# A change to a kernel

A Trainium2 kernel in Tile for eight cores. Each change is traced through the code before it is run; then its result is given, and at the end why.

## The inputs

From the reference program:

~~~python
kernel_name = 'mk_adj_preln_d2_adj_256_86b661'
~~~

The reference program's inputs, by name, type and shape, before any split over the cores:

~~~text
x: bfloat16 [3327, 256]
adj: bfloat16 [3327, 3327]
L0_gnn_weight: bfloat16 [256, 256]
L0_gnn_weight_u: bfloat16 [4, 64, 1]
L0_gnn_weight_v: bfloat16 [4, 64, 1]
L0_gnn_bias: bfloat16 [1, 256]
L0_gnn_proj_w: bfloat16 [256, 256]
L0_gnn_proj_b: bfloat16 [256]
L1_gnn_W1: bfloat16 [64, 256]
L1_gnn_W2: bfloat16 [64, 64]
L1_gnn_W3: bfloat16 [64, 256]
L1_gnn_U1: bfloat16 [2, 256, 256]
L1_gnn_U2: bfloat16 [2, 256, 256]
L1_gnn_ln_g: bfloat16 [256]
L1_gnn_ln_b: bfloat16 [256]
~~~

## The kernel

This version passes the check below.

~~~python
import math
import concourse.bass as bass
import concourse.tile as tile
from concourse import mybir
from concourse.masks import make_identity
BF = mybir.dt.bfloat16
F32 = mybir.dt.float32
A = mybir.AluOpType
AF = mybir.ActivationFunctionType
AX = mybir.AxisListType
N = 3327
NP = 3328
OWN = 416
D = 256
GRP = [list(range(8))]
NBIS = 10
WLOG = math.log(10.0 * N) + 0.02
def input_shard_spec():
    return {}
def rows(it):
    return 128 if it < 3 else 32
def cols(it):
    return slice(it * 128, it * 128 + rows(it))
def kernel(tc, ins, outs):
    nc = tc.nc
    v, s, g, pe, sp = nc.vector, nc.scalar, nc.gpsimd, nc.tensor, nc.sync
    out = outs[0]
    pid = sp.partition_id()
    off = nc.s_assert_within(
        pid * OWN - ((pid + 1) >> 3), 0, N - OWN,
        skip_runtime_bounds_check_because="pid is in 0..7",
    )
    with (
        tc.tile_pool(name="const", bufs=1) as cp,
        tc.tile_pool(name="work", bufs=2) as wp,
        tc.tile_pool(name="ps", bufs=1, space=bass.MemoryType.PSUM) as pp,
    ):
        def big(name):
            return pp.tile([128, 2, 512], F32, name=name, tag="big", bufs=3)
        def tp(name):
            return pp.tile([128, 1024], BF, name=name, tag="tp", bufs=2)
        x_sb = cp.tile([128, 4, D], BF, name="x_sb")
        adjR = cp.tile([128, 3, NP], BF, name="adjR", tag="bigbuf", bufs=1)
        adjS = cp.tile([32, NP], BF, name="adjS", tag="smallbuf", bufs=1)
        adjT = cp.tile([128, 26, OWN], BF, name="adjT")
        sp.dma_start(out=x_sb[:, 0:3, :], in_=ins["x"][bass.ds(off, 384), :].rearrange("(a p) d -> p a d", p=128))
        sp.dma_start(out=x_sb[0:32, 3, :], in_=ins["x"][bass.ds(off + 384, 32), :])
        W = cp.tile([128, 2, D + 4], BF, name="W")
        s.dma_start(out=W[:, :, 0:D], in_=ins["L0_gnn_weight"][:, :].rearrange("(c p) d -> p c d", p=128))
        uvb = cp.tile([128, 2, D], BF, name="uvb")
        g.dma_start(out=uvb[:, 0, :], in_=ins["L0_gnn_weight_u"][:, :, :].rearrange("h o a -> (a h o)").partition_broadcast(128))
        g.dma_start(out=uvb[:, 1, :], in_=ins["L0_gnn_weight_v"][:, :, :].rearrange("h o a -> (a h o)").partition_broadcast(128))
        for a in range(3):
            sp.dma_start(out=adjR[:, a, 0:2912], in_=ins["adj"][bass.ds(off + a * 128, 128), 0:2912])
            sp.dma_start(out=adjR[:, a, 2913:NP], in_=ins["adj"][bass.ds(off + a * 128, 128), 2912:N])
        sp.dma_start(out=adjS[:, 0:2912], in_=ins["adj"][bass.ds(off + 384, 32), 0:2912])
        sp.dma_start(out=adjS[:, 2913:NP], in_=ins["adj"][bass.ds(off + 384, 32), 2912:N])
        v.memset(adjR[:, :, 2912:2913], 0.0)
        v.memset(adjS[:, 2912:2913], 0.0)
        wst = cp.tile([128, 5, 2, D], BF, name="wst", tag="wst")
        s.dma_start(out=wst[:, 0], in_=ins["L0_gnn_proj_w"][:, :].rearrange("(c p) d -> p c d", p=128))
        for n in range(2):
            s.dma_start(out=wst[:, 1 + n], in_=ins["L1_gnn_U1"][n].rearrange("(c p) d -> p c d", p=128))
            s.dma_start(out=wst[:, 3 + n], in_=ins["L1_gnn_U2"][n].rearrange("(c p) d -> p c d", p=128))
        w123 = cp.tile([64, D + D + 64], BF, name="w123")
        g.dma_start(out=w123[:, 0:D], in_=ins["L1_gnn_W1"][:, :])
        g.dma_start(out=w123[:, D:2 * D], in_=ins["L1_gnn_W3"][:, :])
        g.dma_start(out=w123[:, 2 * D:], in_=ins["L1_gnn_W2"][:, :])
        brow = cp.tile([1, 2, D], BF, name="brow")
        g.dma_start(out=brow[:, 0, :], in_=ins["L0_gnn_bias"][:, :])
        g.dma_start(out=brow[:, 1, :], in_=ins["L0_gnn_proj_b"][:].unsqueeze(0))
        lnb = cp.tile([128, 2, D], BF, name="lnb")
        g.dma_start(out=lnb[:, 0, :], in_=ins["L1_gnn_ln_g"][:].partition_broadcast(128))
        g.dma_start(out=lnb[:, 1, :], in_=ins["L1_gnn_ln_b"][:].partition_broadcast(128))
        ident = cp.tile([128, 128], BF, name="ident")
        make_identity(nc, ident[:])
        ones1 = cp.tile([1, 128], BF, name="ones1")
        v.memset(ones1[:], 1.0)
        mhalf = cp.tile([128, 4], F32, name="mhalf")
        v.memset(mhalf[:], -0.5)
        def layernorm_stats(src, it, nm):
            r = rows(it)
            st = wp.tile([128, 6], F32, name="st" + nm, tag="st", bufs=4)
            mv = wp.tile([128, 4], F32, name="mv" + nm, tag="mv", bufs=4)
            v.bn_stats(st[:r], src)
            v.bn_aggr(mv[:r, 0:2], st[:r])
            v.tensor_scalar(mv[:r, 1:2], mv[:r, 1:2], 1e-5, None, op0=A.add)
            g.tensor_tensor(mv[:r, 2:3], mv[:r, 1:2], mhalf[:r, 0:1], op=A.pow)
            v.scalar_tensor_tensor(mv[:r, 3:4], mv[:r, 0:1], -1.0, mv[:r, 2:3], op0=A.mult, op1=A.mult)
            return mv[:r, 2:3], mv[:r, 3:4]
        def transpose_rows(src, nm):
            ps = tp("tp" + nm)
            pv = ps[:, 0:832].rearrange("p (c n) -> p c n", c=2)
            for it in range(4):
                r = rows(it)
                for c in range(2):
                    pe.transpose(pv[:, c, cols(it)], src[:r, it, c * 128:c * 128 + 128], ident[:r, :r])
            dst = cp.tile([128, 2, OWN], BF, name="T" + nm)
            s.copy(dst[:], pv)
            return dst
        h0 = cp.tile([128, 4, D], BF, name="h0")
        for it in range(4):
            r = rows(it)
            rstd, nmr = layernorm_stats(x_sb[:r, it, :], it, "l1_%d" % it)
            s.activation(h0[:r, it, :], x_sb[:r, it, :], AF.Relu, bias=nmr, scale=rstd)
        h0T = transpose_rows(h0, "h0")
        wtmp = cp.tile([128, 2, 2, D], BF, name="wtmp")
        wuv = cp.tile([128, 2, 2, 4], F32, name="wuv")
        for k in range(2):
            v.tensor_tensor(wtmp[:, k], W[:, :, 0:D], uvb[:, k, :].unsqueeze(1).broadcast_to([128, 2, D]), op=A.mult)
            v.tensor_reduce(wuv[:, k], wtmp[:, k].rearrange("p c (h o) -> p c h o", h=4), axis=AX.X, op=A.add)
        v.tensor_copy(W[:, :, D:D + 4], wuv[:, 0])
        wvB = cp.tile([128, 2, 4, 128], BF, name="wvB")
        v.tensor_copy(wvB[:], wuv[:, 1].unsqueeze(3).broadcast_to([128, 2, 4, 128]))
        pay1 = cp.tile([128, 4, 268], BF, name="pay1")
        for it in range(4):
            r = rows(it)
            ps = big("sup%d" % it)
            for c in range(2):
                pe.matmul(ps[:r, 0, 0:D + 4], lhsT=h0T[:, c, cols(it)], rhs=W[:, c, :], start=(c == 0), stop=(c == 1))
            up = wp.tile([128, 4], F32, name="up%d" % it, tag="up", bufs=4)
            s.activation(up[:r], ps[:r, 0, D:D + 4], AF.Exp, scale=0.2)
            wf = wp.tile([128, 4], F32, name="wf%d" % it, tag="wf", bufs=4)
            s.activation(wf[:r], ps[:r, 0, D:D + 4], AF.Exp, scale=0.8)
            v.tensor_copy(pay1[:r, it, 260:264], wf[:r])
            v.tensor_tensor(pay1[:r, it, 264:268], wf[:r], pay1[:r, it, 260:264], op=A.subtract)
            pv = pay1[:r, it, 0:260].rearrange("p (h o) -> p h o", h=4)
            v.tensor_tensor(pv[:, :, 0:64], ps[:r, 0, 0:D].rearrange("p (h o) -> p h o", h=4),
                            up[:r].unsqueeze(2).broadcast_to([r, 4, 64]), op=A.mult)
            v.tensor_copy(pv[:, :, 64:65], up[:r].unsqueeze(2))
        def gather(parts, dst, src, F, cc, sem):
            i1 = cc.remote_dma_broadcast_einops(
                dst[:, 0:24, :].rearrange("p (r a) f -> p r a f", r=8), src[:, 0:3, :],
                remote_sem=sem, repeat="R p a f -> S p R a f")
            i2 = cc.remote_dma_broadcast_einops(
                dst[:, 24:26, :], src[0:32, 3, :], remote_sem=sem,
                repeat="R (u p) f -> S (R p) u f", sizes={"u": 2, "p": 16})
            return i1 + i2
        g1 = cp.tile([128, 26, 268], BF, name="g1", tag="gA")
        with tc.collective(replica_groups=GRP, shared_outs=[g1[:]], sems=1) as cc:
            inc = gather(None, g1, pay1, 268, cc, cc.sems[0])
            cc.wait_inc(cc.sems[0], inc, acquire=[g1[:]])
        rbc = cp.tile([128, 4, OWN], BF, name="rbc")
        for h in range(4):
            ps = big("f2_%d" % h)
            for c in range(2):
                pe.matmul(ps[:, 0, 0:OWN], lhsT=wvB[:, c, h, :], rhs=h0T[:, c, :], start=(c == 0), stop=(c == 1))
            s.activation(rbc[:, h, :], ps[:, 0, 0:OWN], AF.Exp, scale=0.8)
        def transpose_cols(R3, R1, dst, evac, nat=None):
            def src(jt, it):
                S = R3[:, it, :] if it < 3 else R1[:, :]
                if nat is None:
                    return S[:, jt * 128:jt * 128 + 128]
                if jt < 24:
                    st = (jt // 3) * OWN + (jt % 3) * 128
                    return S[:, st:st + 128]
                return nat[:rows(it), it, jt - 24, :]
            for jp in range(13):
                ps = tp("tj")
                pv = ps[:, 0:832].rearrange("p (b n) -> p b n", b=2)
                for b in range(2):
                    for it in range(4):
                        r = rows(it)
                        pe.transpose(pv[:, b, cols(it)], src(jp * 2 + b, it), ident[:r, :r])
                evac(dst[:, 2 * jp:2 * jp + 2, :], pv)
        cnt = [0]
        def evac_mix(o, i):
            cnt[0] += 1
            if cnt[0] % 2:
                v.tensor_copy(o, i)
            else:
                s.copy(o, i)
        adjX = cp.tile([128, 4, 2, 128], BF, name="adjX")
        for it in range(4):
            r = rows(it)
            S = adjR[:, it, :] if it < 3 else adjS[:, :]
            for u in range(2):
                g.tensor_copy(adjX[:r, it, u, :].rearrange("p (r l) -> p r l", r=8),
                              S.rearrange("p (r l) -> p r l", r=8)[:, :, 384 + 16 * u:400 + 16 * u])
        transpose_cols(adjR, adjS, adjT, evac_mix, adjX)
        base = cp.tile([128, 4, D], F32, name="base")
        wT = cp.tile([128, 5, 2, D], BF, name="wT")
        for m in range(5):
            ps = tp("wt%d" % m)
            for ci in range(2):
                for co in range(2):
                    pe.transpose(ps[:, ci * 256 + co * 128:ci * 256 + co * 128 + 128], wst[:, m, co, ci * 128:ci * 128 + 128], ident[:])
            s.copy(wT[:, m], ps[:, 0:512].rearrange("p (c d) -> p c d", c=2))
        wqk = cp.tile([128, 2, 2, 64], BF, name="wqk")
        w2t = cp.tile([64, 64], BF, name="w2t")
        ps = tp("w3t")
        for c in range(2):
            pe.transpose(ps[:, c * 64:c * 64 + 64], w123[:, D + c * 128:D + c * 128 + 128], ident[:64, :64])
        pe.transpose(ps[:64, 128:192], w123[:, 2 * D:], ident[:64, :64])
        v.tensor_copy(wqk[:, 1], ps[:, 0:128].rearrange("p (c e) -> p c e", c=2))
        v.tensor_copy(w2t[:], ps[:64, 128:192])
        ps = big("wq")
        for c in range(2):
            pe.matmul(ps[:, c, 0:64], lhsT=w123[:, c * 128:c * 128 + 128], rhs=w2t[:], start=True, stop=True)
        v.tensor_copy(wqk[:, 0], ps[:, :, 0:64])
        for it in range(4):
            r = rows(it)
            ps = big("pj%d" % it)
            for c in range(2):
                pe.matmul(ps[:r, 0, 0:D], lhsT=h0T[:, c, cols(it)], rhs=wT[:, 0, c, :], start=(c == 0), stop=False)
            for c in range(2):
                pe.matmul(ps[:r, 0, 0:D], lhsT=ones1[:, 0:r], rhs=brow[:, c, :], start=False, stop=(c == 1))
            v.tensor_tensor(base[:r, it, :], ps[:r, 0, 0:D], x_sb[:r, it, :], op=A.add)
        accs = [big("acc0"), big("acc1")]
        wall = cp.tile([128, 26, 4], F32, name="wall")
        v.tensor_tensor(wall[:], g1[:, :, 260:264], g1[:, :, 264:268], op=A.add)
        def acc(it):
            return accs[it // 2][:rows(it), it % 2, :]
        for jt in range(26):
            E = wp.tile([128, 4, OWN], BF, name="E", tag="E", bufs=3)
            for h in range(4):
                v.tensor_scalar(E[:, h, :], rbc[:, h, :], wall[:, jt, h:h + 1], 1.0, op0=A.mult, op1=A.max)
            v.tensor_tensor(E[:], E[:], adjT[:, jt, :].unsqueeze(1).broadcast_to([128, 4, OWN]), op=A.mult)
            for it in range(4):
                for h in range(4):
                    pe.matmul(acc(it)[:, h * 65:h * 65 + 65], lhsT=E[:, h, cols(it)], rhs=g1[:, jt, h * 65:h * 65 + 65],
                              start=(jt == 0 and h == 0), stop=(jt == 25), skip_group_check=True)
        x1 = cp.tile([128, 4, D], F32, name="x1")
        h2 = cp.tile([128, 4, 258], BF, name="h2")
        v.memset(h2[:, :, 256:258], 1.0)
        for it in range(4):
            r = rows(it)
            av = acc(it)[:, 0:260].rearrange("p (h o) -> p h o", h=4)
            rec = wp.tile([128, 4], F32, name="rec", tag="rec", bufs=4)
            v.reciprocal(rec[:r], av[:, :, 64:65].rearrange("p h o -> p (h o)"))
            xv = x1[:r, it, :].rearrange("p (h o) -> p h o", h=4)
            v.tensor_tensor(xv, av[:, :, 0:64], rec[:r].unsqueeze(2).broadcast_to([r, 4, 64]), op=A.mult)
            v.tensor_tensor(x1[:r, it, :], x1[:r, it, :], base[:r, it, :], op=A.add)
            rstd, nmr = layernorm_stats(x1[:r, it, :], it, "l2_%d" % it)
            s.activation(h2[:r, it, 0:D], x1[:r, it, :], AF.Relu, bias=nmr, scale=rstd)
        def project_qk(XT, nm):
            res = []
            for k in (1, 0):
                ps = big("qk" + nm)
                for c in range(2):
                    pe.matmul(ps[:64, 0, 0:OWN], lhsT=wqk[:, c, k, :] if False else wqk[:, k, c, :], rhs=XT[:, c, :], start=(c == 0), stop=(c == 1))
                t = cp.tile([64, OWN], BF, name="qk%d%s" % (k, nm))
                v.tensor_copy(t[:], ps[:64, 0, 0:OWN])
                res.append(t)
            return res
        def search(P, S1, Z):
            T = wp.tile([128, 4], F32, name="T", tag="T")
            tlo = wp.tile([128, 4], F32, name="tlo", tag="tlo")
            tm = wp.tile([128, 4], F32, name="tm", tag="tm")
            S = wp.tile([128, 4], F32, name="S", tag="S")
            dd = wp.tile([128, 4], F32, name="dd", tag="dd")
            junk = wp.tile([128, NP], BF, name="junk", tag="junk", bufs=1)
            for it in range(4):
                r = rows(it)
                src = P[:, it, :] if it < 3 else S1[:, :]
                c1 = slice(it, it + 1)
                v.tensor_scalar(T[:r, c1], Z[:r, c1], 0.9, None, op0=A.mult)
                v.tensor_scalar(tlo[:r, c1], Z[:r, c1], math.exp(-WLOG), None, op0=A.mult)
                for k in range(NBIS):
                    ck = math.exp(WLOG / 2 ** (k + 1))
                    v.tensor_scalar(tm[:r, c1], tlo[:r, c1], ck, None, op0=A.mult)
                    v.scalar_tensor_tensor(junk[:r], src, tm[:r, c1], src, op0=A.is_ge, op1=A.mult, accum_out=S[:r, c1])
                    v.tensor_scalar(dd[:r, c1], S[:r, c1], T[:r, c1], ck - 1.0, op0=A.is_ge, op1=A.mult)
                    v.scalar_tensor_tensor(tlo[:r, c1], dd[:r, c1], 1.0, tlo[:r, c1], op0=A.add, op1=A.mult)
            return tlo
        def attention(kT, qT, nm):
            kall = cp.tile([64, NP], BF, name="kall" + nm, tag="kall", bufs=1)
            with tc.collective(replica_groups=GRP, shared_outs=[kall[:]], sems=1) as cc:
                inc = cc.remote_dma_broadcast_einops(kall[:, 0:3072].rearrange("p (r f) -> p r f", r=8), kT[:, 0:384],
                                                     remote_sem=cc.sems[0], repeat="R p f -> S p R f")
                for u in range(2):
                    inc += cc.remote_dma_broadcast_einops(
                        kall[:, 3072 + u * 128:3200 + u * 128].rearrange("p (r q) -> p r q", r=8),
                        kT[:, 384 + u * 16:400 + u * 16], remote_sem=cc.sems[0], repeat="R p q -> S p R q")
                cc.wait_inc(cc.sems[0], inc, acquire=[kall[:]])
            P = cp.tile([128, 3, NP], BF, name="P" + nm, tag="bigbuf", bufs=1)
            S1 = cp.tile([32, NP], BF, name="S1" + nm, tag="smallbuf", bufs=1)
            Z4 = wp.tile([128, 4, 4], F32, name="Z4", tag="Z4")
            nm_ = wp.tile([128, 4], F32, name="negm", tag="negm")
            Z = wp.tile([128, 4], F32, name="Z", tag="Z")
            for it in range(4):
                r = rows(it)
                dst = P[:, it, :] if it < 3 else S1[:, :]
                for ch in range(4):
                    ps = big("lg")
                    for b in range(2):
                        pe.matmul(ps[:r, b, 0:OWN], lhsT=qT[:, cols(it)], rhs=kall[:, (2 * ch + b) * OWN:(2 * ch + b + 1) * OWN], start=True, stop=True)
                    if ch == 0:
                        v.tensor_reduce(nm_[:r, it:it + 1], ps[:r, :, 0:OWN], axis=AX.XY, op=A.max, negate=True)
                    s.activation(dst[:r, ch * 832:ch * 832 + 832].rearrange("p (b n) -> p b n", b=2), ps[:r, :, 0:OWN], AF.Exp,
                                 bias=nm_[:r, it:it + 1], accum_out=Z4[:r, it, ch:ch + 1])
                v.tensor_reduce(Z[:r, it:it + 1], Z4[:r, it, :], axis=AX.X, op=A.add)
                v.tensor_tensor(Z[:r, it:it + 1], Z[:r, it:it + 1], dst[:r, 2688:2689], op=A.subtract)
                v.memset(dst[:r, 2688:2689], 0.0)
            t = search(P, S1, Z)
            for it in range(4):
                r = rows(it)
                dst = P[:, it, :] if it < 3 else S1[:, :]
                v.scalar_tensor_tensor(dst[:r], dst[:r], t[:r, it:it + 1], dst[:r], op0=A.is_ge, op1=A.mult)
            AT = cp.tile([128, 26, OWN], BF, name="AT" + nm, tag="AT", bufs=1)
            transpose_cols(P, S1, AT, evac_mix)
            return AT
        def matmul_rows(XT_, rhs, addown, nm, dst):
            ac = [big("m0" + nm), big("m1" + nm)]
            for it in range(4):
                r = rows(it)
                a_ = ac[it // 2][:r, it % 2, :]
                for jt in range(26):
                    pe.matmul(a_[:, 0:257], lhsT=XT_[:, jt, cols(it)], rhs=rhs(jt), start=(jt == 0), stop=(jt == 25))
                rec = wp.tile([128, 1], F32, name="rc" + nm, tag="rc", bufs=4)
                if addown is not None:
                    tmp = wp.tile([128, 257], F32, name="tm" + nm, tag="tmm", bufs=2)
                    v.tensor_tensor(tmp[:r], a_[:, 0:257], addown[:r, it, 0:257], op=A.add)
                    v.reciprocal(rec[:r], tmp[:r, 256:257])
                    v.tensor_scalar(dst[:r, it, 0:D], tmp[:r, 0:D], rec[:r, 0:1], None, op0=A.mult)
                else:
                    v.reciprocal(rec[:r], a_[:, 256:257])
                    v.tensor_scalar(dst[:r, it, 0:D], a_[:, 0:D], rec[:r, 0:1], None, op0=A.mult)
        h2T = transpose_rows(h2, "h2")
        kT, qT = project_qk(h2T, "a")
        x2 = cp.tile([128, 4, D], F32, name="x2")
        gx = cp.tile([128, 26, 258], BF, name="gx", tag="gx")
        AT = None
        with tc.collective(replica_groups=GRP, shared_outs=[gx[:]], sems=1) as cc:
            inc = gather(None, gx, h2, 258, cc, cc.sems[0])
            cc.wait_inc(cc.sems[0], inc, acquire=[gx[:]])
        AT = attention(kT, qT, "a")
        xf = cp.tile([128, 4, 258], BF, name="xf")
        xa = cp.tile([128, 4, 258], BF, name="xa")
        v.memset(xf[:, :, 256:258], 1.0)
        v.memset(xa[:, :, 256:258], 1.0)
        matmul_rows(adjT, lambda jt: gx[:, jt, 0:257], h2, "f", xf)
        matmul_rows(AT, lambda jt: gx[:, jt, 0:257], None, "a", xa)
        xaT = transpose_rows(xa, "xa")
        xfT = transpose_rows(xf, "xf")
        kT, qT = project_qk(xaT, "b")
        gf = cp.tile([128, 26, 258], BF, name="gf")
        ga = cp.tile([128, 26, 258], BF, name="ga", tag="gA")
        with tc.collective(replica_groups=GRP, shared_outs=[gf[:], ga[:]], sems=1) as cc:
            inc = gather(None, gf, xf, 258, cc, cc.sems[0]) + gather(None, ga, xa, 258, cc, cc.sems[0])
            cc.wait_inc(cc.sems[0], inc, acquire=[gf[:], ga[:]])
        AT = attention(kT, qT, "b")
        xf2 = cp.tile([128, 4, 258], BF, name="xf2")
        xa2 = cp.tile([128, 4, 258], BF, name="xa2")
        matmul_rows(adjT, lambda jt: gf[:, jt, 0:257], xf, "g", xf2)
        matmul_rows(AT, lambda jt: ga[:, jt, 0:257], None, "b", xa2)
        xa2T = transpose_rows(xa2, "xa2")
        xf2T = transpose_rows(xf2, "xf2")
        yo = cp.tile([128, 4, D], BF, name="yo", tag="wst2")
        for it in range(4):
            r = rows(it)
            ps = big("z%d" % it)
            i = 0
            for m, t in ((1, xfT), (3, xaT), (2, xf2T), (4, xa2T)):
                for c in range(2):
                    pe.matmul(ps[:r, 0, 0:D], lhsT=t[:, c, cols(it)], rhs=wT[:, m, c, :], start=(i == 0), stop=(i == 7))
                    i += 1
            v.tensor_tensor(x2[:r, it, :], ps[:r, 0, 0:D], h2[:r, it, 0:D], op=A.add)
            rstd, nmr = layernorm_stats(x2[:r, it, :], it, "l3_%d" % it)
            s.activation(x2[:r, it, :], x2[:r, it, :], AF.Identity, bias=nmr, scale=rstd)
            v.tensor_tensor(x2[:r, it, :], x2[:r, it, :], lnb[:r, 0, :], op=A.mult)
            v.tensor_tensor(x2[:r, it, :], x2[:r, it, :], lnb[:r, 1, :], op=A.add)
            v.tensor_tensor(yo[:r, it, :], x2[:r, it, :], x1[:r, it, :], op=A.add)
        gy = cp.tile([128, 8, 3, D], BF, name="gy", tag="gx")
        gz = cp.tile([32, 8, D], BF, name="gz", tag="wst")
        with tc.collective(replica_groups=GRP, shared_outs=[gy[:], gz[:]], sems=1) as cc:
            i1 = cc.remote_dma_broadcast_einops(gy[:], yo[:, 0:3, :], remote_sem=cc.sems[0], repeat="R p a f -> S p R a f")
            i2 = cc.remote_dma_broadcast_einops(gz[:], yo[0:32, 3, :], remote_sem=cc.sems[0], repeat="R p f -> S p R f")
            cc.wait_inc(cc.sems[0], i1 + i2, acquire=[gy[:], gz[:]])
        for a in range(3):
            (sp if a % 2 else s).dma_start(out=out[0:2912, :].rearrange("(r l) d -> l r d", r=7)[a * 128:a * 128 + 128], in_=gy[:, 0:7, a, :])
        sp.dma_start(out=out[0:2912, :].rearrange("(r l) d -> l r d", r=7)[384:416], in_=gz[:, 0:7, :])
        s.dma_start(out=out[2912:2911 + 128, :], in_=gy[1:128, 7, 0, :])
        s.dma_start(out=out[2911 + 128:2911 + 384, :].rearrange("(a p) d -> p a d", p=128), in_=gy[:, 7, 1:3, :])
        sp.dma_start(out=out[2911 + 384:N, :], in_=gz[:, 7, :])
~~~

## The check

Each version is built for the chip and then run in the instruction-level simulator with its race detector on. The run must end, and the outputs must be finite and agree with the reference within bounds. A version can fail by a data race, a semaphore race, a deadlock, NaN or inf, wrong values, a read of memory that it has not written, or a refusal by the build. The simulator fills memory that was never written with NaN and refuses most reads of bytes that still belong to an earlier tile. Tile gives a tile its slot at its first write; tiles of one tag take their slots in the order in which the code first writes them, while other ready work may be reordered; a deadlock over slots is found when the kernel is built. The race detector takes semaphore waits and drains, with what follows from them, as order. Queue order serves between TensorE's matmuls and transposes, except in the row-tile case below; on another engine it does not order a compute instruction's write after an earlier compute instruction's read, whatever the distance. It also counts as data races, when nothing orders them, two engines on one PSUM bank and 32-partition quadrant, reads included; two matmuls from different row tiles of one tiling mode into one bank and quadrant; and two Pool instructions in which different Q7 cores both read or both write the same 16 partitions, the cores being counted from each operand's start partition. A wait on an engine's compute instruction covers its earlier compute instructions. Most reads of SBUF or PSUM bytes last written under another tensor's name are refused, padding included.

## Change 1, to the kernel above

~~~diff
--- before.py
+++ after.py
@@ -14,6 +14,8 @@
 D = 256
 GRP = [list(range(8))]
 NBIS = 10
+NB = (7, 7, 6, 6)
+GB = (0, 7, 14, 20)
 WLOG = math.log(10.0 * N) + 0.02
 def input_shard_spec():
     return {}
@@ -40,7 +42,7 @@
         def tp(name):
             return pp.tile([128, 1024], BF, name=name, tag="tp", bufs=2)
         x_sb = cp.tile([128, 4, D], BF, name="x_sb")
-        adjR = cp.tile([128, 3, NP], BF, name="adjR", tag="bigbuf", bufs=1)
+        adjRs = [cp.tile([128, NP], BF, name="adjR%d" % a, tag="P%d" % a, bufs=1) for a in range(3)]
         adjS = cp.tile([32, NP], BF, name="adjS", tag="smallbuf", bufs=1)
         adjT = cp.tile([128, 26, OWN], BF, name="adjT")
         sp.dma_start(out=x_sb[:, 0:3, :], in_=ins["x"][bass.ds(off, 384), :].rearrange("(a p) d -> p a d", p=128))
@@ -51,17 +53,13 @@
         g.dma_start(out=uvb[:, 0, :], in_=ins["L0_gnn_weight_u"][:, :, :].rearrange("h o a -> (a h o)").partition_broadcast(128))
         g.dma_start(out=uvb[:, 1, :], in_=ins["L0_gnn_weight_v"][:, :, :].rearrange("h o a -> (a h o)").partition_broadcast(128))
         for a in range(3):
-            sp.dma_start(out=adjR[:, a, 0:2912], in_=ins["adj"][bass.ds(off + a * 128, 128), 0:2912])
-            sp.dma_start(out=adjR[:, a, 2913:NP], in_=ins["adj"][bass.ds(off + a * 128, 128), 2912:N])
+            sp.dma_start(out=adjRs[a][:, 0:2912], in_=ins["adj"][bass.ds(off + a * 128, 128), 0:2912])
+            sp.dma_start(out=adjRs[a][:, 2913:NP], in_=ins["adj"][bass.ds(off + a * 128, 128), 2912:N])
         sp.dma_start(out=adjS[:, 0:2912], in_=ins["adj"][bass.ds(off + 384, 32), 0:2912])
         sp.dma_start(out=adjS[:, 2913:NP], in_=ins["adj"][bass.ds(off + 384, 32), 2912:N])
-        v.memset(adjR[:, :, 2912:2913], 0.0)
+        for a in range(3):
+            v.memset(adjRs[a][:, 2912:2913], 0.0)
         v.memset(adjS[:, 2912:2913], 0.0)
-        wst = cp.tile([128, 5, 2, D], BF, name="wst", tag="wst")
-        s.dma_start(out=wst[:, 0], in_=ins["L0_gnn_proj_w"][:, :].rearrange("(c p) d -> p c d", p=128))
-        for n in range(2):
-            s.dma_start(out=wst[:, 1 + n], in_=ins["L1_gnn_U1"][n].rearrange("(c p) d -> p c d", p=128))
-            s.dma_start(out=wst[:, 3 + n], in_=ins["L1_gnn_U2"][n].rearrange("(c p) d -> p c d", p=128))
         w123 = cp.tile([64, D + D + 64], BF, name="w123")
         g.dma_start(out=w123[:, 0:D], in_=ins["L1_gnn_W1"][:, :])
         g.dma_start(out=w123[:, D:2 * D], in_=ins["L1_gnn_W3"][:, :])
@@ -72,22 +70,43 @@
         lnb = cp.tile([128, 2, D], BF, name="lnb")
         g.dma_start(out=lnb[:, 0, :], in_=ins["L1_gnn_ln_g"][:].partition_broadcast(128))
         g.dma_start(out=lnb[:, 1, :], in_=ins["L1_gnn_ln_b"][:].partition_broadcast(128))
+        wst = cp.tile([128, 5, 2, D], BF, name="wst", tag="wst")
+        g.dma_start(out=wst[:, 0], in_=ins["L0_gnn_proj_w"][:, :].rearrange("(c p) d -> p c d", p=128))
+        for n in range(2):
+            g.dma_start(out=wst[:, 1 + n], in_=ins["L1_gnn_U1"][n].rearrange("(c p) d -> p c d", p=128))
+            g.dma_start(out=wst[:, 3 + n], in_=ins["L1_gnn_U2"][n].rearrange("(c p) d -> p c d", p=128))
         ident = cp.tile([128, 128], BF, name="ident")
         make_identity(nc, ident[:])
         ones1 = cp.tile([1, 128], BF, name="ones1")
         v.memset(ones1[:], 1.0)
+        mone = cp.tile([128, 1], F32, name="mone")
+        v.memset(mone[:], -1.0)
+        bblk = cp.tile([128, 128], F32, name="bblk")
+        v.tensor_copy(bblk[:].rearrange("p (b r) -> p b r", b=4), ident[:, 0:32].unsqueeze(1).broadcast_to([128, 4, 32]))
+        for q in range(1, 4):
+            v.tensor_tensor(bblk[:].rearrange("p (b r) -> p b r", b=4), bblk[:].rearrange("p (b r) -> p b r", b=4),
+                            ident[:, 32 * q:32 * q + 32].unsqueeze(1).broadcast_to([128, 4, 32]), op=A.add)
+        identf = cp.tile([128, 128], F32, name="identf")
+        v.tensor_copy(identf[:], ident[:])
+        onef = cp.tile([1, 1], F32, name="onef")
+        v.memset(onef[:], 1.0)
         mhalf = cp.tile([128, 4], F32, name="mhalf")
         v.memset(mhalf[:], -0.5)
-        def layernorm_stats(src, it, nm):
-            r = rows(it)
-            st = wp.tile([128, 6], F32, name="st" + nm, tag="st", bufs=4)
-            mv = wp.tile([128, 4], F32, name="mv" + nm, tag="mv", bufs=4)
-            v.bn_stats(st[:r], src)
-            v.bn_aggr(mv[:r, 0:2], st[:r])
-            v.tensor_scalar(mv[:r, 1:2], mv[:r, 1:2], 1e-5, None, op0=A.add)
-            g.tensor_tensor(mv[:r, 2:3], mv[:r, 1:2], mhalf[:r, 0:1], op=A.pow)
-            v.scalar_tensor_tensor(mv[:r, 3:4], mv[:r, 0:1], -1.0, mv[:r, 2:3], op0=A.mult, op1=A.mult)
-            return mv[:r, 2:3], mv[:r, 3:4]
+        def layernorm(src, dst, nm, func):
+            mv = wp.tile([128, 4, 2], F32, name="mv" + nm, tag="mv")
+            rs = wp.tile([128, 4, 2], F32, name="rs" + nm, tag="rs")
+            v.memset(mv[:], 1.0)
+            for it in range(4):
+                r = rows(it)
+                st = wp.tile([128, 6], F32, name="st" + nm, tag="st", bufs=4)
+                v.bn_stats(st[:r], src[:r, it, :])
+                v.bn_aggr(mv[:r, it, :], st[:r])
+            v.tensor_scalar(rs[:, :, 1], mv[:, :, 1], 1e-5, None, op0=A.add)
+            g.tensor_tensor(rs[:, :, 0], rs[:, :, 1], mhalf[:], op=A.pow)
+            v.scalar_tensor_tensor(rs[:, :, 1], mv[:, :, 0], -1.0, rs[:, :, 0], op0=A.mult, op1=A.mult)
+            for it in range(4):
+                r = rows(it)
+                s.activation(dst[:r, it, 0:D], src[:r, it, :], func, bias=rs[:r, it, 1:2], scale=rs[:r, it, 0:1])
         def transpose_rows(src, nm):
             ps = tp("tp" + nm)
             pv = ps[:, 0:832].rearrange("p (c n) -> p c n", c=2)
@@ -99,10 +118,7 @@
             s.copy(dst[:], pv)
             return dst
         h0 = cp.tile([128, 4, D], BF, name="h0")
-        for it in range(4):
-            r = rows(it)
-            rstd, nmr = layernorm_stats(x_sb[:r, it, :], it, "l1_%d" % it)
-            s.activation(h0[:r, it, :], x_sb[:r, it, :], AF.Relu, bias=nmr, scale=rstd)
+        layernorm(x_sb, h0, "a", AF.Relu)
         h0T = transpose_rows(h0, "h0")
         wtmp = cp.tile([128, 2, 2, D], BF, name="wtmp")
         wuv = cp.tile([128, 2, 2, 4], F32, name="wuv")
@@ -148,7 +164,7 @@
             s.activation(rbc[:, h, :], ps[:, 0, 0:OWN], AF.Exp, scale=0.8)
         def transpose_cols(R3, R1, dst, evac, nat=None):
             def src(jt, it):
-                S = R3[:, it, :] if it < 3 else R1[:, :]
+                S = R3[it][:, :] if it < 3 else R1[:, :]
                 if nat is None:
                     return S[:, jt * 128:jt * 128 + 128]
                 if jt < 24:
@@ -173,11 +189,11 @@
         adjX = cp.tile([128, 4, 2, 128], BF, name="adjX")
         for it in range(4):
             r = rows(it)
-            S = adjR[:, it, :] if it < 3 else adjS[:, :]
+            S = adjRs[it][:, :] if it < 3 else adjS[:, :]
             for u in range(2):
                 g.tensor_copy(adjX[:r, it, u, :].rearrange("p (r l) -> p r l", r=8),
                               S.rearrange("p (r l) -> p r l", r=8)[:, :, 384 + 16 * u:400 + 16 * u])
-        transpose_cols(adjR, adjS, adjT, evac_mix, adjX)
+        transpose_cols(adjRs, adjS, adjT, evac_mix, adjX)
         base = cp.tile([128, 4, D], F32, name="base")
         wT = cp.tile([128, 5, 2, D], BF, name="wT")
         for m in range(5):
@@ -212,14 +228,21 @@
         def acc(it):
             return accs[it // 2][:rows(it), it % 2, :]
         for jt in range(26):
-            E = wp.tile([128, 4, OWN], BF, name="E", tag="E", bufs=3)
-            for h in range(4):
+            E = wp.tile([128, 3, OWN], BF, name="E", tag="E", bufs=3)
+            F = wp.tile([128, OWN], BF, name="F", tag="F", bufs=3)
+            for h in range(2):
                 v.tensor_scalar(E[:, h, :], rbc[:, h, :], wall[:, jt, h:h + 1], 1.0, op0=A.mult, op1=A.max)
-            v.tensor_tensor(E[:], E[:], adjT[:, jt, :].unsqueeze(1).broadcast_to([128, 4, OWN]), op=A.mult)
+            s.activation(E[:, 2, :], rbc[:, 2, :], AF.Relu, bias=mone[:, 0:1], scale=wall[:, jt, 2:3])
+            s.activation(F[:], rbc[:, 3, :], AF.Relu, bias=mone[:, 0:1], scale=wall[:, jt, 3:4])
+            v.tensor_tensor(E[:], E[:], adjT[:, jt, :].unsqueeze(1).broadcast_to([128, 3, OWN]), op=A.mult)
+            g.tensor_tensor(F[:], F[:], adjT[:, jt, :], op=A.mult)
             for it in range(4):
+                pe.matmul(acc(it)[:, 130:260], lhsT=adjT[:, jt, cols(it)], rhs=g1[:, jt, 130:260],
+                          start=(jt == 0), stop=False, skip_group_check=True)
                 for h in range(4):
-                    pe.matmul(acc(it)[:, h * 65:h * 65 + 65], lhsT=E[:, h, cols(it)], rhs=g1[:, jt, h * 65:h * 65 + 65],
-                              start=(jt == 0 and h == 0), stop=(jt == 25), skip_group_check=True)
+                    src = E[:, h, cols(it)] if h < 3 else F[:, cols(it)]
+                    pe.matmul(acc(it)[:, h * 65:h * 65 + 65], lhsT=src, rhs=g1[:, jt, h * 65:h * 65 + 65],
+                              start=False, stop=(jt == 25), skip_group_check=True)
         x1 = cp.tile([128, 4, D], F32, name="x1")
         h2 = cp.tile([128, 4, 258], BF, name="h2")
         v.memset(h2[:, :, 256:258], 1.0)
@@ -231,8 +254,7 @@
             xv = x1[:r, it, :].rearrange("p (h o) -> p h o", h=4)
             v.tensor_tensor(xv, av[:, :, 0:64], rec[:r].unsqueeze(2).broadcast_to([r, 4, 64]), op=A.mult)
             v.tensor_tensor(x1[:r, it, :], x1[:r, it, :], base[:r, it, :], op=A.add)
-            rstd, nmr = layernorm_stats(x1[:r, it, :], it, "l2_%d" % it)
-            s.activation(h2[:r, it, 0:D], x1[:r, it, :], AF.Relu, bias=nmr, scale=rstd)
+        layernorm(x1, h2, "b", AF.Relu)
         def project_qk(XT, nm):
             res = []
             for k in (1, 0):
@@ -243,27 +265,58 @@
                 v.tensor_copy(t[:], ps[:64, 0, 0:OWN])
                 res.append(t)
             return res
-        def search(P, S1, Z):
+        def step(k):
+            return WLOG / 2 ** (k + 1)
+        def search(Ps, Z):
             T = wp.tile([128, 4], F32, name="T", tag="T")
-            tlo = wp.tile([128, 4], F32, name="tlo", tag="tlo")
-            tm = wp.tile([128, 4], F32, name="tm", tag="tm")
-            S = wp.tile([128, 4], F32, name="S", tag="S")
-            dd = wp.tile([128, 4], F32, name="dd", tag="dd")
+            tl = wp.tile([128, 4], F32, name="tl", tag="tl")
+            v.tensor_scalar(T[:], Z[:], 0.9, None, op0=A.mult)
+            tm, S, dd = [], [], []
+            for it in range(1, 4):
+                tm.append(wp.tile([128, 1], F32, name="tm%d" % it, tag="tm%d" % it))
+                S.append(wp.tile([128, 1], F32, name="S%d" % it, tag="S%d" % it))
+                dd.append(wp.tile([128, 1], F32, name="dd%d" % it, tag="dd%d" % it))
+                v.tensor_scalar(tm[-1][:], Z[:, it:it + 1], math.exp(-WLOG + step(0)), None, op0=A.mult)
             junk = wp.tile([128, NP], BF, name="junk", tag="junk", bufs=1)
-            for it in range(4):
-                r = rows(it)
-                src = P[:, it, :] if it < 3 else S1[:, :]
-                c1 = slice(it, it + 1)
-                v.tensor_scalar(T[:r, c1], Z[:r, c1], 0.9, None, op0=A.mult)
-                v.tensor_scalar(tlo[:r, c1], Z[:r, c1], math.exp(-WLOG), None, op0=A.mult)
-                for k in range(NBIS):
-                    ck = math.exp(WLOG / 2 ** (k + 1))
-                    v.tensor_scalar(tm[:r, c1], tlo[:r, c1], ck, None, op0=A.mult)
-                    v.scalar_tensor_tensor(junk[:r], src, tm[:r, c1], src, op0=A.is_ge, op1=A.mult, accum_out=S[:r, c1])
-                    v.tensor_scalar(dd[:r, c1], S[:r, c1], T[:r, c1], ck - 1.0, op0=A.is_ge, op1=A.mult)
-                    v.scalar_tensor_tensor(tlo[:r, c1], dd[:r, c1], 1.0, tlo[:r, c1], op0=A.add, op1=A.mult)
-            return tlo
-        def attention(kT, qT, nm):
+            junk2 = wp.tile([128, NP], BF, name="junk2", tag="junk2", bufs=1)
+            nz = wp.tile([128, 1], F32, name="nz", tag="nz")
+            t0 = wp.tile([128, 1], F32, name="t0", tag="t0")
+            th = wp.tile([128, 1], F32, name="th", tag="th")
+            b1 = wp.tile([128, 1], F32, name="b1", tag="b1")
+            G0 = wp.tile([128, 1], F32, name="G0", tag="G0")
+            sg = wp.tile([128, 1], F32, name="sg", tag="sg")
+            w1 = wp.tile([128, 1], F32, name="w1", tag="w1")
+            cc = wp.tile([128, 1], F32, name="cc", tag="cc")
+            fac = wp.tile([128, 1], F32, name="fac", tag="fac")
+            s.mul(nz[:], Z[:, 0:1], -0.1)
+            s.mul(t0[:], Z[:, 0:1], math.exp(-WLOG + step(0)))
+            for k in range(NBIS):
+                last = k == NBIS - 1
+                hi = 1.0 if last else math.exp(step(k + 1))
+                lo = math.exp(-step(k)) if last else math.exp(-step(k + 1))
+                s.activation(junk2[:], Ps[0][:], AF.Sign, bias=t0[:], scale=-1.0, accum_out=sg[:])
+                s.activation(b1[:], t0[:], AF.Identity, bias=nz[:], scale=NP / 2.0)
+                s.mul(th[:], t0[:], 0.5)
+                s.activation(w1[:], sg[:], AF.Identity, bias=b1[:], scale=th[:])
+                s.activation(junk2[:], Ps[0][:], AF.Relu, bias=t0[:], scale=-1.0, accum_out=G0[:])
+                s.activation(cc[:], w1[:], AF.Sign, bias=G0[:], scale=-1.0)
+                s.activation(fac[:], cc[:], AF.Copy, bias=(hi + lo) / 2, scale=(hi - lo) / 2)
+                s.activation(tl[:, 0:1] if last else t0[:], t0[:], AF.Copy, scale=fac[:])
+                for i in range(3):
+                    n = Ps[i + 1].shape[1]
+                    v.scalar_tensor_tensor(junk[:, 0:n], Ps[i + 1][:], tm[i][:], Ps[i + 1][:], op0=A.is_ge, op1=A.mult, accum_out=S[i][:])
+                    if i == 2:
+                        ps = tp("ss").bitcast(F32)
+                        pe.matmul(ps[:, 0:1], lhsT=bblk[:], rhs=S[i][:], start=True, stop=True)
+                        sv = ps[:, 0:1]
+                    else:
+                        sv = S[i][:]
+                    v.tensor_scalar(dd[i][:], sv, T[:, i + 1:i + 2], hi - lo, op0=A.is_ge, op1=A.mult)
+                    v.scalar_tensor_tensor(tl[:, i + 1:i + 2] if last else tm[i][:], dd[i][:], lo, tm[i][:], op0=A.add, op1=A.mult)
+            return tl
+        P3 = cp.tile([128, 896], BF, name="P3")
+        v.memset(P3[:], 0.0)
+        def attention(kT, qT, nm, during):
             kall = cp.tile([64, NP], BF, name="kall" + nm, tag="kall", bufs=1)
             with tc.collective(replica_groups=GRP, shared_outs=[kall[:]], sems=1) as cc:
                 inc = cc.remote_dma_broadcast_einops(kall[:, 0:3072].rearrange("p (r f) -> p r f", r=8), kT[:, 0:384],
@@ -273,32 +326,93 @@
                         kall[:, 3072 + u * 128:3200 + u * 128].rearrange("p (r q) -> p r q", r=8),
                         kT[:, 384 + u * 16:400 + u * 16], remote_sem=cc.sems[0], repeat="R p q -> S p R q")
                 cc.wait_inc(cc.sems[0], inc, acquire=[kall[:]])
-            P = cp.tile([128, 3, NP], BF, name="P" + nm, tag="bigbuf", bufs=1)
-            S1 = cp.tile([32, NP], BF, name="S1" + nm, tag="smallbuf", bufs=1)
+            P = [cp.tile([128, NP], BF, name="P%d%s" % (it, nm), tag="P%d" % it, bufs=1) for it in range(3)]
+            mx = wp.tile([128, 4, 4], F32, name="mx", tag="mx")
             Z4 = wp.tile([128, 4, 4], F32, name="Z4", tag="Z4")
-            nm_ = wp.tile([128, 4], F32, name="negm", tag="negm")
+            nmx = wp.tile([128, 4], F32, name="negm", tag="negm")
             Z = wp.tile([128, 4], F32, name="Z", tag="Z")
-            for it in range(4):
-                r = rows(it)
-                dst = P[:, it, :] if it < 3 else S1[:, :]
+            def logit_chunk(it, ch):
+                ps = big("lg")
+                for b in range(2):
+                    pe.matmul(ps[:, b, 0:OWN], lhsT=qT[:, cols(it)], rhs=kall[:, (2 * ch + b) * OWN:(2 * ch + b + 1) * OWN], start=True, stop=True)
+                return ps
+            def logit_fold():
+                ps = big("lg")
+                for q in range(4):
+                    n = NB[q] * 128
+                    for b in range(2):
+                        m = 512 if b == 0 else n - 512
+                        st = GB[q] * 128 + b * 512
+                        pe.matmul(ps[32 * q:32 * q + 32, b, 0:m], lhsT=qT[:, cols(3)], rhs=kall[:, st:st + m], start=True, stop=True)
+                return ps
+            def dup(it, t, off, p0):
+                v.tensor_tensor(Z[p0:, it:it + 1], Z[p0:, it:it + 1], t[p0:, off:off + 1], op=A.subtract)
+                v.memset(t[p0:, off:off + 1], 0.0)
+            ps = logit_fold()
+            psv = ps[:].rearrange("p b n -> p (b n)")
+            for lo_, hi_, n in ((0, 64, 896), (64, 128, 768)):
+                v.tensor_reduce(mx[lo_:hi_, 3, 0:1], psv[lo_:hi_, 0:n], axis=AX.X, op=A.max)
+            pt = tp("mt").bitcast(F32)
+            pe.transpose(pt[0:1, 0:128], mx[:, 3, 0:1], identf[:])
+            m1 = wp.tile([1, 128], F32, name="m1", tag="m1")
+            v.tensor_reduce(m1[:, 0:32], pt[0:1, 0:128].rearrange("p (q r) -> p r q", q=4), axis=AX.X, op=A.max, negate=True)
+            v.tensor_copy(m1[:].rearrange("p (q r) -> p q r", q=4)[:, 1:4, :], m1[:, 0:32].unsqueeze(1).broadcast_to([1, 3, 32]))
+            pt = tp("mt2").bitcast(F32)
+            pe.matmul(pt[:, 0:1], lhsT=m1[:], rhs=onef[:], start=True, stop=True)
+            v.tensor_copy(nmx[:, 3:4], pt[:, 0:1])
+            for it in range(3):
                 for ch in range(4):
-                    ps = big("lg")
-                    for b in range(2):
-                        pe.matmul(ps[:r, b, 0:OWN], lhsT=qT[:, cols(it)], rhs=kall[:, (2 * ch + b) * OWN:(2 * ch + b + 1) * OWN], start=True, stop=True)
-                    if ch == 0:
-                        v.tensor_reduce(nm_[:r, it:it + 1], ps[:r, :, 0:OWN], axis=AX.XY, op=A.max, negate=True)
-                    s.activation(dst[:r, ch * 832:ch * 832 + 832].rearrange("p (b n) -> p b n", b=2), ps[:r, :, 0:OWN], AF.Exp,
-                                 bias=nm_[:r, it:it + 1], accum_out=Z4[:r, it, ch:ch + 1])
-                v.tensor_reduce(Z[:r, it:it + 1], Z4[:r, it, :], axis=AX.X, op=A.add)
-                v.tensor_tensor(Z[:r, it:it + 1], Z[:r, it:it + 1], dst[:r, 2688:2689], op=A.subtract)
-                v.memset(dst[:r, 2688:2689], 0.0)
-            t = search(P, S1, Z)
-            for it in range(4):
-                r = rows(it)
-                dst = P[:, it, :] if it < 3 else S1[:, :]
-                v.scalar_tensor_tensor(dst[:r], dst[:r], t[:r, it:it + 1], dst[:r], op0=A.is_ge, op1=A.mult)
+                    ps = logit_chunk(it, ch)
+                    v.tensor_reduce(mx[:, it, ch:ch + 1], ps[:, :, 0:OWN], axis=AX.XY, op=A.max)
+                v.tensor_reduce(nmx[:, it:it + 1], mx[:, it, :], axis=AX.X, op=A.max, negate=True)
+            for it in range(3):
+                for ch in range(4):
+                    ps = logit_chunk(it, ch)
+                    s.activation(P[it][:, ch * 832:ch * 832 + 832].rearrange("p (b n) -> p b n", b=2), ps[:, :, 0:OWN], AF.Exp,
+                                 bias=nmx[:, it:it + 1], accum_out=Z4[:, it, ch:ch + 1])
+                v.tensor_reduce(Z[:, it:it + 1], Z4[:, it, :], axis=AX.X, op=A.add)
+                dup(it, P[it], 2688, 0)
+            ps = logit_fold()
+            psv = ps[:].rearrange("p b n -> p (b n)")
+            zp = wp.tile([128, 1], F32, name="zp", tag="zp")
+            for lo_, hi_, n in ((0, 64, 896), (64, 128, 768)):
+                s.activation(P3[lo_:hi_, 0:n], psv[lo_:hi_, 0:n], AF.Exp, bias=nmx[lo_:hi_, 3:4], accum_out=zp[lo_:hi_, :])
+            v.tensor_tensor(zp[96:, :], zp[96:, :], P3[96:, 128:129], op=A.subtract)
+            v.memset(P3[96:, 128:129], 0.0)
+            pt = tp("zt").bitcast(F32)
+            pe.matmul(pt[:, 0:1], lhsT=bblk[:], rhs=zp[:], start=True, stop=True)
+            v.tensor_copy(Z[:, 3:4], pt[:, 0:1])
+            during()
+            Ps = P + [P3]
+            t = search(Ps, Z)
             AT = cp.tile([128, 26, OWN], BF, name="AT" + nm, tag="AT", bufs=1)
-            transpose_cols(P, S1, AT, evac_mix)
+            ne = [0]
+            def evac(o, i):
+                ne[0] += 1
+                if ne[0] % 2:
+                    s.copy(o, i)
+                else:
+                    v.tensor_copy(o, i)
+            msk = wp.tile([128, NP], BF, name="msk", tag="junk", bufs=1)
+            for it in (1, 2, 0, 3):
+                n = Ps[it].shape[1]
+                v.tensor_scalar(msk[:, 0:n], Ps[it][:], t[:, it:it + 1], None, op0=A.is_ge)
+                v.tensor_tensor(Ps[it][:], Ps[it][:], msk[:, 0:n], op=A.mult)
+                if it < 3:
+                    for j0 in range(0, 26, 8):
+                        nb = min(8, 26 - j0)
+                        ps = tp("at")
+                        pv = ps[:].rearrange("p (b n) -> p b n", b=8)
+                        for b in range(nb):
+                            pe.transpose(pv[:, b, :], Ps[it][:, (j0 + b) * 128:(j0 + b + 1) * 128], ident[:])
+                        evac(AT[:, j0:j0 + nb, cols(it)], pv[:, 0:nb, :])
+                else:
+                    ps = tp("at")
+                    pv = ps[:].rearrange("p (b n) -> p b n", n=32)
+                    for q in range(4):
+                        for b in range(NB[q]):
+                            pe.transpose(pv[:, GB[q] + b, :], P3[32 * q:32 * q + 32, b * 128:b * 128 + 128], ident[32 * q:32 * q + 32, 32 * q:32 * q + 32])
+                    evac(AT[:, :, cols(3)], pv[:, 0:26, :])
             return AT
         def matmul_rows(XT_, rhs, addown, nm, dst):
             ac = [big("m0" + nm), big("m1" + nm)]
@@ -320,29 +434,30 @@
         kT, qT = project_qk(h2T, "a")
         x2 = cp.tile([128, 4, D], F32, name="x2")
         gx = cp.tile([128, 26, 258], BF, name="gx", tag="gx")
-        AT = None
-        with tc.collective(replica_groups=GRP, shared_outs=[gx[:]], sems=1) as cc:
-            inc = gather(None, gx, h2, 258, cc, cc.sems[0])
-            cc.wait_inc(cc.sems[0], inc, acquire=[gx[:]])
-        AT = attention(kT, qT, "a")
         xf = cp.tile([128, 4, 258], BF, name="xf")
         xa = cp.tile([128, 4, 258], BF, name="xa")
         v.memset(xf[:, :, 256:258], 1.0)
         v.memset(xa[:, :, 256:258], 1.0)
-        matmul_rows(adjT, lambda jt: gx[:, jt, 0:257], h2, "f", xf)
+        def during_a():
+            with tc.collective(replica_groups=GRP, shared_outs=[gx[:]], sems=1) as cc:
+                inc = gather(None, gx, h2, 258, cc, cc.sems[0])
+                cc.wait_inc(cc.sems[0], inc, acquire=[gx[:]])
+            matmul_rows(adjT, lambda jt: gx[:, jt, 0:257], h2, "f", xf)
+        AT = attention(kT, qT, "a", during_a)
         matmul_rows(AT, lambda jt: gx[:, jt, 0:257], None, "a", xa)
         xaT = transpose_rows(xa, "xa")
         xfT = transpose_rows(xf, "xf")
         kT, qT = project_qk(xaT, "b")
-        gf = cp.tile([128, 26, 258], BF, name="gf")
+        gf = cp.tile([128, 26, 258], BF, name="gf", tag="gx")
         ga = cp.tile([128, 26, 258], BF, name="ga", tag="gA")
-        with tc.collective(replica_groups=GRP, shared_outs=[gf[:], ga[:]], sems=1) as cc:
-            inc = gather(None, gf, xf, 258, cc, cc.sems[0]) + gather(None, ga, xa, 258, cc, cc.sems[0])
-            cc.wait_inc(cc.sems[0], inc, acquire=[gf[:], ga[:]])
-        AT = attention(kT, qT, "b")
         xf2 = cp.tile([128, 4, 258], BF, name="xf2")
         xa2 = cp.tile([128, 4, 258], BF, name="xa2")
-        matmul_rows(adjT, lambda jt: gf[:, jt, 0:257], xf, "g", xf2)
+        def during_b():
+            with tc.collective(replica_groups=GRP, shared_outs=[gf[:], ga[:]], sems=1) as cc:
+                inc = gather(None, gf, xf, 258, cc, cc.sems[0]) + gather(None, ga, xa, 258, cc, cc.sems[0])
+                cc.wait_inc(cc.sems[0], inc, acquire=[gf[:], ga[:]])
+            matmul_rows(adjT, lambda jt: gf[:, jt, 0:257], xf, "g", xf2)
+        AT = attention(kT, qT, "b", during_b)
         matmul_rows(AT, lambda jt: ga[:, jt, 0:257], None, "b", xa2)
         xa2T = transpose_rows(xa2, "xa2")
         xf2T = transpose_rows(xf2, "xf2")
@@ -356,11 +471,12 @@
                     pe.matmul(ps[:r, 0, 0:D], lhsT=t[:, c, cols(it)], rhs=wT[:, m, c, :], start=(i == 0), stop=(i == 7))
                     i += 1
             v.tensor_tensor(x2[:r, it, :], ps[:r, 0, 0:D], h2[:r, it, 0:D], op=A.add)
-            rstd, nmr = layernorm_stats(x2[:r, it, :], it, "l3_%d" % it)
-            s.activation(x2[:r, it, :], x2[:r, it, :], AF.Identity, bias=nmr, scale=rstd)
+        layernorm(x2, x2, "c", AF.Identity)
+        for it in range(4):
+            r = rows(it)
             v.tensor_tensor(x2[:r, it, :], x2[:r, it, :], lnb[:r, 0, :], op=A.mult)
-            v.tensor_tensor(x2[:r, it, :], x2[:r, it, :], lnb[:r, 1, :], op=A.add)
-            v.tensor_tensor(yo[:r, it, :], x2[:r, it, :], x1[:r, it, :], op=A.add)
+            g.tensor_tensor(base[:r, it, :], x1[:r, it, :], lnb[:r, 1, :], op=A.add)
+            v.tensor_tensor(yo[:r, it, :], x2[:r, it, :], base[:r, it, :], op=A.add)
         gy = cp.tile([128, 8, 3, D], BF, name="gy", tag="gx")
         gz = cp.tile([32, 8, D], BF, name="gz", tag="wst")
         with tc.collective(replica_groups=GRP, shared_outs=[gy[:], gz[:]], sems=1) as cc:
~~~

### Trace

1. The hunks in order.
 - Constants `NB`, `GB`.
 - `adjR` splits into three `adjRs`, tags `P0`..`P2`; the memset of column 2912 is split likewise.
 - The `wst` loads move to the gpsimd queue.
 - `mone`, `bblk`, `identf`, `onef` are added.
 - `layernorm` replaces `layernorm_stats` (tags `mv`, `rs`, `st`).
 - `transpose_cols` and `adjX` index a list.
 - The aggregation loop splits into `E` (3 heads) and `F`, with an added adjT matmul.
 - `search` is rewritten: tile 0 on ScalarE, tiles 1 to 3 on VectorE, a `bblk` matmul into a `tp` tile.
 - `attention` folds row tile 3 into `P3` [128, 896] and takes a `during` callback; transposes now go 8 blocks to a `tp` bank, with a folded form for tile 3.
 - `gf` joins tag `gx`.
 - The tail uses `layernorm` and a gpsimd add into `base`.

2. Space. PSUM is unchanged: `big` 3 x 2 banks plus `tp` 2 x 1 bank, 8 in all. In SBUF `gf` no longer holds 13416 bytes of its own, while `junk2` adds 6656, `P3` 1792, and `bblk` and `identf` 512 each. The total goes down.

3. Layernorm. Does `rs[:, :, 1]` read unwritten `mv` rows for it=3? `v.memset(mv[:], 1.0)` fills all 128 partitions before `bn_aggr` overwrites 32 of them. The pow on gpsimd reads a full `mhalf`, with all operands at partition 0, so each Q7 core keeps its own partitions. The final activation reads only `[:r]`. Closed.

4. Aggregation. `max(r*w,1) = relu(r*w-1)+1`, so adj times g1 plus adj times the relu term gives the same sum. At jt=0 the adjT matmul has `start=True` on columns 130:260 and clears the whole bank's bits, as the Trainium skill's PSUM page describes. Heads 0 and 1 then find clear bits and overwrite; heads 2 and 3 accumulate. Each `it` has its own bank. At jt=25 `stop` is on the head matmuls. `mone` and `wall` are written first. Closed.

5. `bblk[p, 32b+r]` is the sum over q of `ident[p, 32q+r]`, that is 1 where p mod 32 = r. A matmul with it sums the four folded partitions of each row and places the sum on all four. `Z[:, 3:4]` and the i=2 sum in `search` are right.

6. Search arithmetic. With n the count below t, `sg = 2n - NP`, so `w1 = t*n - 0.1Z`, while `G0 = t*n - sum(P<t)`. `cc` is positive exactly when the kept sum exceeds 0.9Z. The factors: k=0 gives hi = e^step(1), lo = e^-step(1), and as step(0) = 2*step(1) this equals the earlier bisection; k=9 gives hi = 1, lo = e^-step(9). `sv` on VectorE is one PSUM input. Values hold.

7. Fold. q=0: n=896, widths 512 and 384, from column 0. q=2: n=768, widths 512 and 256, from 14*128=1792. q=3: start 2560, end 3328. Blocks 7+7+6+6 = 26. Padding column 2688 is block 21, so q=3, b=1, column 128, as `P3[96:, 128:129]` uses. Readers take 896 columns of partitions 0-63 and 768 of 64-127, all written. Columns 768:896 of the lower half of `P3` keep the memset zeros, also in the second attention, as masking keeps zero.

8. Are the fold matmuls into one bank a race? All take `qT[:, cols(3)]` and `kall` from partition 0 with K=64, so one row tile; only the output quadrant changes. Different column tiles may share a bank. Closed.

9. Slots. `gf` takes `gx`'s slot after `matmul_rows(... "f")` and `matmul_rows(AT, ... "a", xa)` have read it; `gy` follows `gf`. `msk` takes `junk`'s slot after the search and writes `0:n` before reading `0:n`. `P0`..`P2` are first written by adjacency loads, read by the transposes and `adjX`, then taken by the `P` tiles. Order of first writes matches code order; no cycle is visible.

10. Transposes for it < 3: `Ps[it][:, ...]` has K=128, so the full array; `nb` is 8, 8, 8, 2, and 8*128 bf16 fill one 2 KiB bank. One row tile. Closed.

11. Transposes for it = 3. The code is `pe.transpose(pv[:, GB[q] + b, :], P3[32 * q:32 * q + 32, b * 128:b * 128 + 128], ident[32 * q:32 * q + 32, 32 * q:32 * q + 32])`. Both inputs start at partition 32q, with K=32 and 128 output partitions. Which row tile does each use? The Trainium skill's TensorE page takes the row position from where the operands start in SBUF: q=0 gives row 0, q=1 row 32, q=2 row 64, q=3 row 96. All have the same 32-row, 128-column shape, so one tiling mode.

12. Where do they write? `ps = tp("at")` is a single tile of 1024 bf16 = 2048 bytes, one bank. Each transpose covers partitions 0-127, so all four quadrants. q=0, b=6 writes columns 192:224; the next instruction, q=1, b=0, writes columns 224:256 in the same bank and quadrants from row tile 32. Columns are disjoint, yet the collision is by bank and quadrant. The same happens at q=1 to 2 (block 13 to 14) and 2 to 3 (19 to 20).

13. Does something order them? No instruction on another engine sits between: the loop issues 26 transposes in a row, and `evac` comes after them. Queue order between TensorE instructions serves except across row tiles of one tiling mode in one bank and quadrant. The Trainium skill's PSUM page says two TensorE writes from different row tiles of one tiling mode into one bank and quadrant raise the collision and that software must synchronise them. Tile gives two TensorE instructions queue order only. The suspicion follows through to a race, present on every schedule, in the first attention.

14. The tail: `base` is last read when forming `x1`, then rewritten by gpsimd from partition 0, and VectorE reads it under the same name. No fault.

15. Weighing. Nothing earlier fails on the printed lines. The forecast is a data race: the folded transposes of `P3` from row tiles 0, 32, 64 and 96 meet in one `tp` bank with no wait between them.

Verdict before the run: it fails with a data race (chance of passing: 6 in 100).

### Result

The version failed with a data race.

~~~text
concourse.bass_interp.WorkerRaceCondition: Worker process crashed during simulation: 1 (exit code 1), 2 (exit code 1), 3 (exit code 1), 4 (exit code 1), 5 (exit code 1), 6 (exit code 1), 7 (exit code 1), 8 (exit code 1)
Worker 1 raised bass_rust.PsumBankConflict: PSUM bank conflict (core 0): PE WRITE(at_1906) and the earlier PE WRITE(at_1906) both use PSUM bank 1, partitions 0-31, and nothing orders them: the earlier instruction is PE instruction #1929 and engine PE is only synchronized with PE instructions through #1907. PSUM collision: two Tensor Engine matmuls from different row tiles (stationary operands at SBUF partitions 0 and 32, tiling mode 32x128) write the same PSUM bank quadrant (partitions 0-127 and 0-127) without ordering. The PE array runs different row tiles of one tiling mode concurrently; on  [cut]
Prior Instruction I-1913 :  PE Matmult out=[dt.bfloat16@at_1906_set+192:[[1024, 128], [1, 32]]] in=[dt.bfloat16@ident_146_set:[[128, 32], [1, 32]], dt.bfloat16@P3_1258_set+768:[[896, 32], [1, 128]]] start_tensor_calc=True stop_tensor_calc=True is_transpose=True tile_size=(32, 128) tile_position=(0, 0) ldweights=False  layer=timed_kernel
Current Instruction I-1914 :  PE Matmult out=[dt.bfloat16@at_1906_set+224:[[1024, 128], [1, 32]]] in=[dt.bfloat16@ident_146_set+4128:[[128, 32], [1, 32]], dt.bfloat16@P3_1258_set+28672:[[896, 32], [1, 128]]] start_tensor_calc=True stop_tensor_calc=True is_transpose=True tile_size=(32, 128) tile_position=(32, 0) ldweights=False  layer=timed_kernel
Prior Instruction Traceback:
File "kernel.py", line 446, in kernel
AT = attention(kT, qT, "a", during_a)
File "kernel.py", line 414, in attention
pe.transpose(pv[:, GB[q] + b, :], P3[32 * q:32 * q + 32, b * 128:b * 128 + 128], ident[32 * q:32 * q + 32, 32 * q:32 * q + 32])
~~~

## Trying a fix

Steps 11 to 13 found this. I-1913 is q=0, b=6 (`P3` offset 768, output +192, row tile 0); I-1914 is q=1, b=0 (28672 = 32*896, output +224, row tile 32). Both write `at_1906`, bank 1. The message is cut. A bank tile per `q`, evacuated separately, supplies the order.

~~~diff
--- before.py
+++ after.py
@@ -408,10 +408,10 @@
                         evac(AT[:, j0:j0 + nb, cols(it)], pv[:, 0:nb, :])
                 else:
-                    ps = tp("at")
-                    pv = ps[:].rearrange("p (b n) -> p b n", n=32)
                     for q in range(4):
+                        ps = tp("at")
+                        pv = ps[:].rearrange("p (b n) -> p b n", n=32)
                         for b in range(NB[q]):
-                            pe.transpose(pv[:, GB[q] + b, :], P3[32 * q:32 * q + 32, b * 128:b * 128 + 128], ident[32 * q:32 * q + 32, 32 * q:32 * q + 32])
-                    evac(AT[:, :, cols(3)], pv[:, 0:26, :])
+                            pe.transpose(pv[:, b, :], P3[32 * q:32 * q + 32, b * 128:b * 128 + 128], ident[32 * q:32 * q + 32, 32 * q:32 * q + 32])
+                        evac(AT[:, GB[q]:GB[q] + NB[q], cols(3)], pv[:, 0:NB[q], :])
             return AT
         def matmul_rows(XT_, rhs, addown, nm, dst):
~~~

Two live `tp` tiles are in different banks. With `bufs=2`, q=2 and q=3 reuse banks only after the evacuations of the slots' earlier tiles, and those evacuations waited for the transposes, so row tiles are ordered. The widths 7, 7, 6, 6 from blocks 0, 7, 14, 20 cover all 26 blocks of `AT`. PSUM space is unchanged. The main risk is a hidden fault in the second attention or the tail, since the run stopped in the first attention. Chance of passing: 86 in 100.

The patched version passed the check.

The run confirms the forecast: the check passes, the second attention and the tail included; the patched version was not run on a chip. The patch cures the fault: neighbouring row tiles write different banks, and `evac` of the slot's earlier tile orders a row tile's reuse of a bank. Nothing orders q=0 against q=1, and nothing has to, since they share no bank. The patch gives up one run of 26 transposes with a single `evac`, now four, and q=2 and q=3 each wait for the `evac` of the slot's earlier tile. The second attention uses the same mended lines.

## Why change 1 failed

The Trainium skill's PSUM page gives the deciding rule, which the message repeats: TensorE writes from different row tiles of one tiling mode into one bank and quadrant must be synchronised by software, and disjoint columns do not help.

Before the change, `transpose_cols` read `S1` and `ident[:r, :r]` from partition 0, so row tile 0 alone served these writes. The fault may show on a chip too: the same page measured `PSUM_COLLISION` (status 1004) or silently wrong sums for matmuls from different row tiles.

The trace in hindsight. The forecast was right, and steps 11 to 13 decided it: row tile from the start partition, one bank, only queue order between.

The first result did not settle the places after the first folded transposes of `P3`. The patched version keeps the code of the tail in step 14, and it passed. Step 8's fold matmuls of the first attention ran before the failure without a report, and the patched version passed with those of the second as well.

To carry over. When small PE transposes or matmuls are fed from slices starting at partitions 0, 32, 64 and 96, check whether outputs of different row tiles of one tiling mode share a PSUM bank and quadrant with only queue order between them, since queue order does not serve there and disjoint columns do not help.
